# A change to a kernel

A Trainium2 kernel in raw Bass. Each change is traced through the code before it is run; then its result is given, and at the end why.

## The inputs

From the reference program:

~~~python
kernel_name = 'mk_gps_d4_gnn_r8_b511d7'
~~~

The reference program's inputs, by name, type and shape:

~~~text
x: float32 [512, 768]
src: int32 [8704]
dst: int32 [8704]
edge_attr_256: float32 [8704, 256]
edge_type_3: int32 [8704]
edge_type_4: int32 [8704]
L0_gnn_Wn: float32 [768, 768]
L0_gnn_bn: float32 [768]
L0_gnn_We: float32 [768, 256]
L0_gnn_be: float32 [768]
L0_gnn_W1: float32 [3, 768, 1536]
L0_gnn_b1: float32 [3, 768]
L0_gnn_ln_g: float32 [3, 768]
L0_gnn_ln_b: float32 [3, 768]
L0_gnn_W2: float32 [3, 768, 768]
L0_gnn_b2: float32 [3, 768]
L0_gnn_Wqkv: float32 [2304, 768]
L0_gnn_bqkv: float32 [2304]
L0_gnn_Wo: float32 [768, 768]
L0_gnn_bo: float32 [768]
L0_mix_qkv_w: float32 [2304, 768]
L0_mix_qkv_b: float32 [2304]
L0_mix_proj_w: float32 [768, 768]
L0_mix_proj_b: float32 [768]
L0_mix_rf: float32 [256, 96]
L0_ffn_Ws: float32 [768, 8]
L0_ffn_bs: float32 [8]
L0_ffn_W1: float32 [8, 768, 384]
L0_ffn_b1: float32 [8, 384]
L0_ffn_W2: float32 [8, 384, 768]
L0_ffn_b2: float32 [8, 768]
L1_gnn_W1: float32 [3, 768, 768]
L1_gnn_q1: float32 [768, 4]
L1_gnn_k1: float32 [768, 4]
L1_gnn_b1: float32 [768]
L1_gnn_W2: float32 [3, 768, 768]
L1_gnn_q2: float32 [768, 1]
L1_gnn_k2: float32 [768, 1]
L1_gnn_b2: float32 [768]
L1_mix_W_qkv: float32 [768, 2304]
L1_mix_W_proj: float32 [768, 768]
L1_mix_b_proj: float32 [768]
L1_mix_gamma: float32 [768]
L1_mix_beta: float32 [768]
L1_mix_random_features: float32 [256, 64]
L1_ffn_in_weight: float32 [384, 768]
L1_ffn_in_bias: float32 [384]
L1_ffn_out_weight: float32 [384, 768]
L2_gnn_W1: float32 [4, 768, 768]
L2_gnn_root1: float32 [768, 768]
L2_gnn_b1: float32 [768]
L2_gnn_W2: float32 [4, 768, 768]
L2_gnn_root2: float32 [768, 768]
L2_gnn_b2: float32 [768]
L2_gnn_W3: float32 [4, 768, 768]
L2_gnn_root3: float32 [768, 768]
L2_gnn_b3: float32 [768]
L2_mix_w_qkv: float32 [768, 2304]
L2_mix_w_proj: float32 [768, 768]
L2_mix_b_proj: float32 [768]
L2_ffn_Wg: float32 [768, 8]
L2_ffn_W1: float32 [8, 768, 384]
L2_ffn_b1: float32 [8, 384]
L2_ffn_W2: float32 [8, 384, 768]
L2_ffn_b2: float32 [8, 768]
L3_gnn_W_fc: float32 [64, 64]
L3_gnn_attn_l: float32 [12, 64]
L3_gnn_attn_r: float32 [12, 64]
L3_gnn_W_res: float32 [64, 64]
L3_mix_w_qkv: float32 [768, 2304]
L3_mix_w_proj: float32 [768, 768]
L3_mix_b_proj: float32 [768]
L3_ffn_gate_weight: float32 [16, 768]
L3_ffn_Wg: float32 [16, 3072, 768]
L3_ffn_Wu: float32 [16, 3072, 768]
L3_ffn_Wd: float32 [16, 768, 3072]
L3_ffn_Ws_g: float32 [1536, 768]
L3_ffn_Ws_u: float32 [1536, 768]
L3_ffn_Ws_d: float32 [768, 1536]
~~~

## The kernel

This version passes the check below. Parts that the changes do not touch are left out, as marked.

~~~python
import numpy as np
import concourse.bass as bass
from concourse import mybir
from contextlib import ExitStack, contextmanager
N, D, P = 512, 768, 128
E, EC = 8704, 8704 // 128
KC, NT = D // P, N // P
H8, D8 = 8, 96
M_RF = 256
SLOT, RING = 1024, 6
NB = 4
ME, MF = 8, 384
BLOCK, OVER = 64, 7
BLOCKS = ME + OVER
SETS = -(-BLOCKS // 2)
# ... lines 16 to 22 left out
NPAIR = NE // 2
FB, FC = FX // 512, FX // P
XSLOT, XRING = KC * 512, 6
SHARED = 1536
SHARED_UP, SHARED_DOWN, SRING = 425, 449, 8
UNITS, SHARED_FIRST = 18, 16
DOWN = [[0, 1], [2], [3, 4], [5], [6, 7], [8], [9, 10], [11]]
REL3, REL4 = 3, 4
# ... lines 31 to 51 left out
    at, out = 0, {}
# ... lines 53 to 56 left out
class Tally:
    around = None
    def __init__(self, sem, known):
        self.sem, self.known, self.found = sem, dict(known), known
        self.n, self.loop, self.final = 0, None, bool(known)
    def tick(self, label=None):
        self.n += 1
        if label is not None:
            self.found[label] = (self.n, self.loop[0] if self.loop else None)
        return 1
    def now(self, ahead=0):
        if not self.loop:
            return self.n + ahead
        name, it = self.loop
        return it * self.known.get(("step", name), 1) + (self.n + ahead)
    def at(self, label, back=0):
        n, name = self.known[label] if self.final else (1, None)
        if name is None:
            return n
        step, times = self.known[("step", name)], self.known[("times", name)]
        if Tally.around and Tally.around[0] == name:
            return Tally.around[1] * step + (n - back * step)
        return n + (times - 1) * step
def program(nc, io, tables):
    f32, bf16, f16, i32 = mybir.dt.float32, mybir.dt.bfloat16, mybir.dt.float16, mybir.dt.int32
    ALU, ACT, AX = mybir.AluOpType, mybir.ActivationFunctionType, mybir.AxisListType
    ctx = ExitStack()
    with ctx:
# ... lines 85 to 89 left out
        CNT, A_, B_, C_, D_, XN_, T_, QK_, PQ_, XT_, WR_, E_, F_, END = (
            0, 32, 44, 56, 68, 80, 92, 108, 116, 124, 136, 160, 172, 184)
        mem_at = -(-nc.sbuf_base // 32) * 32
        mem = sb("mem", [P, END * KB])
        f32r = mybir.dt.float32r
        def rounded(name, kb, shape, rows=P):
            return nc.alloc_sbuf_tensor_at(name, [rows] + list(shape), f32r, offset=mem_at + int(kb * 1024))
        def area(kb, a, b, c=None, rows=P):
            size = a * b * (c or 1)
            v = mem[0:rows, int(kb * KB):int(kb * KB) + size]
            if c is None:
                return v.rearrange("p (a b) -> p a b", a=a)
            return v.rearrange("p (a b c) -> p a b c", a=a, b=b)
        def chunks(kb, n=KC):
            return area(kb, n, N)
        def tokens(kb):
            return area(kb, NT, D)
        def heads96(kb):
            return area(kb, H8, N, rows=D8)
        cnt = [area(CNT + 8 * r, NT, N) for r in range(4)]
        XT, XN = chunks(XT_), chunks(XN_)
# ... lines 111 to 152 left out
        bias_parts = area(E_ + 4.5, 3, BIAS // 2, rows=2 * ME).bitcast(bf16)
        moe_y = [area(A_ + 45, 1, D)[:, 0, :], area(E_ + 9, 1, D)[:, 0, :]]
        logit_rows = area(PQ_ + 6, 1, N, rows=ME)[:, 0, :]
        zeros = area(F_ + 4, 1, D)[:, 0, :]
        weights_g = [area(CNT + 8, NT, N), area(CNT + 16, NT, N), area(CNT + 24, NT, N), area(E_ + 12, NT, N)]
        x_ring = area(0, XRING, XSLOT)
        shared_hidden = area(72, 4, N)
        shared_ring = area(E_, SRING, D)
        x_rows = tokens(T_)
        place = [area(QK_ - 4, NT, P), area(QK_ - 2, NT, P)]
        place_t, x_out = area(QK_, 2, N), area(QK_ + 4, 1, D)[:, 0, :]
# ... lines 164 to 171 left out
        ident, ones = sb("ident", [P, P]), sb("ones", [P, P])
        EV = sb("EV", [P, 2, N])
        mean, rstd = sb("mean", [P, N]), sb("rstd", [P, N])
        diag = [buf[:, :].rearrange("p (t d) -> p t d", t=NT) for buf in (mean, rstd)]
# ... lines 176 to 184 stand in the diff
            sb(n, [P, 1]) for n in ("eps_col", "shift_col", "round_col", "unround_col", "warm_col"))
        one_row, shift_row, shift_high_row = sb("one_row", [1, P], bf16), sb("shift_row", [1, N], bf16), sb("shift_high_row", [1, N], bf16)
        down8 = sb("down8", [P, ME])
        key_of = sb("key_of", [96, 24], bf16)
# ... lines 189 to 194 left out
        over_f, over_i = sb("over_f", [1, 4, OVER]), sb("over_i", [1, 3, OVER], i32)
        slot_i = sb("slot_i", [P, NT], i32)
# ... lines 197 to 203 left out
                 ("bank_full", "bank_free", "tile_free", "x_tile_free", "agg_done", "act_done", "dve_done", "pool_done")}
        bank_full, bank_free, tile_free, x_tile_free, agg_done, act_done, dve_done, pool_done = (tally[n] for n in tally)
# ... lines 206 to 210 left out
        onehot_ready, onehot_used = sem("onehot_ready"), sem("onehot_used")
        spilled = [sem(f"spilled{r}") for r in range(REL4 + 1)]
# ... lines 213 to 216 left out
        zeros_out, bias_out = sem("zeros_out"), sem("bias_out")
        inverse_out, inverse_in, large_in = sem("inverse_out"), sem("inverse_in"), sem("large_in")
# ... lines 219 to 227 left out
        def col(name, i, rows=P):
# ... lines 229 to 232 left out
        def bank_at(label):
            return bank[(bank_free.known.get(label, (1, None))[0] - 1) % NB]
        @contextmanager
        def loop(eng, name, times, mine):
# ... lines 237 to 242 left out
            for t, start in zip(mine, starts):
                step = t.n - start
# ... lines 245 to 277 left out
        def _(sp):
# ... lines 279 to 283 left out
            def place_of(n):
                layer, at = divmod(n - 2 * KC, 3 * KC + 2)
# ... lines 286 to 319 left out
                        sp.wait_ge(bank_full.sem, bank_full.at((tag, "rows", KC - 1)))
# ... lines 321 to 345 left out
        def _(pool):
# ... lines 347 to 376 left out
            nc.gpsimd.tensor_copy(pair_rows[:, :].rearrange("p (e r) -> p e r", e=2),
                                  pair_of[:, :].rearrange("p (e a) -> p e a", a=1).to_broadcast([6, 2, BLOCK])).then_inc(
# ... lines 379 to 383 left out
            for p in range(SETS):
                pool.dma_start(by_slot[p * P:(p + 1) * P, :], zeros).then_inc(zeros_out, 16)
            for name, shape in SMALL:
                pool.dma_start(small[name][tuple(slice(None) for _ in shape)], io[name]).then_inc(small_in, 16)
            for by_dst, by_src, heads in LOGITS:
                for j, name in enumerate((by_dst, by_src)):
                    if heads == 1:
                        pool.dma_start(logit_w[1][:, j, :], io[name].rearrange("p k a -> p (k a)")).then_inc(small_in, 16)
                    else:
                        pool.dma_start(logit_w[heads][:, :, j * heads:(j + 1) * heads], io[name]).then_inc(small_in, 16)
# ... lines 394 to 397 left out
            nc.gpsimd.memset(small["rf1"][64:128, 0, :], -0.5).then_inc(pool_done.sem, pool_done.tick("rf1_upper"))
            pool.wait_ge(pool_done.sem, pool_done.at("rf1_upper"))
            nc.gpsimd.memset(small["rf1"][0:64, 1, :], -0.5).then_inc(pool_done.sem, pool_done.tick("norm_rows"))
            pool.wait_ge(pool_done.sem, pool_done.at("norm_rows"))
# ... lines 402 to 417 stand in the diff
                step(scalars, at[:, 0, 1:2], at[:, 1, 1:2], -1.0, beyond - 1.0, ALU.mult, ALU.add)
                step(scalars, at[:, 0, 0:1], at[:, 1, 1:2], 0.0, None, ALU.is_gt)
                step(tensors, at[:, 2, 1:2], at[:, 0, 0:1], at[:, 0, 1:2], ALU.mult)
                def whole_part(to, of, size):
                    step(scalars, at[:, to, :], at[:, of, :], 1.0 / size, -(size - 1) / 2 / size, ALU.mult, ALU.add)
                    step(scalars, at[:, to, :], at[:, to, :], ROUND, None, ALU.add)
                    step(scalars, at[:, to, :], at[:, to, :], -ROUND, None, ALU.add)
                def combine(to, a, by, b):
                    step(scalars, at[:, 7, :], at[:, a, :], by, None, ALU.mult)
                    step(tensors, at[:, to, :], at[:, 7, :], at[:, b, :], ALU.add)
                whole_part(3, 2, N)
                combine(4, 3, -float(N), 2)
                whole_part(5, 3, NT)
                combine(6, 5, -float(NT), 3)
                combine(5, 6, float(P), 5)
                whole_part(6, 4, P)
                combine(6, 6, float(N - P * NT * N), 5)
                combine(6, 4, float(NT * N), 6)
                for n in range(3):
# ... lines 437 to 465 stand in the diff
            def moe(tag):
                nth = 1 + (tag == "moe2")
                pool.wait_ge(dve_done.sem, dve_done.at((tag, "slots")))
                pool.wait_ge(bank_free.sem, bank_free.at((tag, "rows", KC - 1)))
                for t in range(NT):
                    pool.indirect_dma_start(out=by_slot, out_offset=bass.IndirectOffsetOnAxis(ap=slot_i[:, t:t + 1], axis=0),
                                            in_=moe_rows[:, t, :], in_offset=None).then_inc(rows_out, 16)
                pool.wait_ge(rows_out, 16 * NT * nth)
                for n, (start, stop) in ((1, (1, 4)), (2, (4, SETS))):
                    pool.dma_start(slot_rows[n // 2][:, start % 4:(stop - 1) % 4 + 1, :],
                                   by_slot[start * P:stop * P, :].rearrange("(q s) d -> s q d", s=P)).then_inc(slots_in[n], 16)
                for p in range(SETS - 1):
                    pool.wait_ge(dve_done.sem, dve_done.at((tag, "y", p, 1)))
                    pool.dma_start(y_by_slot[p * P:p * P + P, :], moe_y[p % 2]).then_inc(y_out[p % 2], 16)
                for n, done in enumerate(y_out):
                    pool.wait_ge(done, 16 * (SETS // 2 - n) * nth)
                pool.wait_ge(y_last, 16 * nth)
                for t in range(NT):
                    pool.indirect_dma_start(out=moe_rows[:, t, :], out_offset=None, in_=y_by_slot,
                                            in_offset=bass.IndirectOffsetOnAxis(ap=slot_i[:, t:t + 1], axis=0)).then_inc(y_in[t], 16)
# ... lines 486 to 493 left out
            for part in range(2):
# ... lines 495 to 497 left out
                nc.gpsimd.tensor_tensor(left, bias_left, bias_parts[:, part, :], ALU.subtract).then_inc(
# ... lines 499 to 503 left out
            pool.wait_ge(zeros_out, 16 * SETS)
# ... lines 505 to 510 left out
            for r in range(REL4):
                pool.dma_start(cnt[r], io["scratch"][r]).then_inc(reloaded[0], 16)
            pool.dma_start(late_inverse.rearrange("p r n -> p (r n)"), inverse_rows.to_broadcast([P, REL4 * N])).then_inc(inverse_in, 16)
            pool.wait_ge(dve_done.sem, dve_done.at(("routb_x", KC - 1)))
            pool.dma_start(cnt[0], io["scratch"][REL4]).then_inc(reloaded[1], 16)
            moe("moe2")
            pool.wait_ge(dve_done.sem, dve_done.at(("xy", KC - 1)))
            for n, (c, kind) in enumerate(shared_tiles):
# ... lines 519 to 521 left out
                to = shared_ring[:, n % SRING, :]
# ... lines 523 to 529 left out
        def _(pe):
# ... lines 531 to 540 left out
            def open_bank():
                if bank_full.loop or bank_full.n >= NB:
                    pe.wait_ge(bank_free.sem, bank_full.now(1 - NB))
                return bank[bank_full.n % NB]
            def group(out, pairs, last=True):
                pairs = list(pairs)
                for n, (lhsT, rhs) in enumerate(pairs):
                    end = n == len(pairs) - 1
                    ins = mm(out, lhsT, rhs, n == 0, end, last and end)
                return ins
# ... lines 551 to 555 left out
                    value = it * (16 * (tile_free.known.get(("step", name), RING) // RING)) + value
# ... lines 557 to 564 left out
            def linear(label, n_out, tiles, moving, ready=None, width=P, extra=None, squares_of=None):
                total = sum(n for n, _ in tiles) + (extra is not None)
                for m in range(n_out):
                    out = open_bank()[0:width, :]
                    k = 0
                    for n, rows in tiles:
                        slot = take_tile()
                        for j in range(n):
                            if m == 0 and ready:
                                ready(k)
                            k += 1
                            ins = mm(out, ring[0:rows, slot, j * width:(j + 1) * width], moving(k - 1),
                                     k == 1, k == total, k == total)
                        if k < total - (extra is not None):
                            state["pending"] = tile_free
                    if extra is not None:
                        ins = mm(out, ring[0:ME, slot, KC * P:KC * P + P], extra, False, True, True)
                    state["pending"] = tile_free
                    ins.then_inc(bank_full.sem, bank_full.tick((label, m)))
                    if m == 1 and squares_of:
                        pe.wait_ge(dve_done.sem, dve_done.at((squares_of, "sq_part")))
                        mm(bank[6][:, :], ones[:, :], mean[:, :], last=True).then_inc(
                            agg_done.sem, agg_done.tick((squares_of, "var")))
            def to_tokens(label, source, ready=None):
                blocks = [(t, m) for t in range(NT) for m in range(KC)]
                for n in range(KC):
                    out = open_bank()
                    for j, (t, m) in enumerate(blocks[4 * n:4 * n + 4]):
                        if ready and t == 0:
                            ready(m)
                        ins = mm(out[:, j * P:(j + 1) * P], source[:, m, t * P:(t + 1) * P], None, last=j == 3, transpose=True)
                    ins.then_inc(bank_full.sem, bank_full.tick((label, n)))
# ... lines 597 to 630 left out
                    v1_steps(v1_at + 3, v1_at + 2 * KC)
                for k in range(FILL if label == "lny" else 0):
                    mm(bank[5][:, :], ones[:, :], sq[:, k, :])
            def after(what, label, back=0):
# ... lines 635 to 645 stand in the diff
            pe.wait_ge(x_in, 16)
            pe.wait_ge(pool_done.sem, pool_done.at("consts"))
            for n in range(BATCHES):
                pe.wait_ge(onehot_ready, 4 * n + 4)
                for b in range(4):
# ... lines 651 to 655 left out
                    ins.then_inc(onehot_used, 1)
# ... lines 657 to 660 left out
            for p in range(len(PACKED)):
                for g, (start, stop) in enumerate(GROUPS):
                    n = len(GROUPS) * p + g
                    banks = bank[:4] if n % 2 == 0 else bank[4:]
                    if n >= 2:
                        pe.wait_ge(act_done.sem, act_done.at(("group", n - 2)))
# ... lines 667 to 673 left out
                    for chunk in range(start, stop):
                        done = EC * p + chunk
                        a, b = onehot_a[:, done % AHEAD, :], onehot_b[:, done % AHEAD, :]
                        pe.wait_ge(onehot_ready, EC + done + 1)
                        for c in range(NT):
                            ins = nc.tensor.matmul(banks[c][:, :], a[:, c * P:(c + 1) * P], b, start=False, stop=chunk == stop - 1)
                        ins.then_inc(onehot_used, 1)
            pe.wait_ge(act_done.sem, act_done.at(("group", len(GROUPS) * len(PACKED) - 2)))
# ... lines 682 to 696 left out
            def softmax_attention():
                linear("v0", KC, WHOLE, of(chunks(A_)), lambda k: pe.wait_ge(dve_done.sem, dve_done.at(("nodes_2", k))))
# ... lines 699 to 791 left out
                    ins.then_inc(bank_full.sem, bank_full.tick((tag, "rows", n)))
# ... lines 793 to 1006 left out
            def elu_attention():
                linear("v4", KC, WHOLE, of(centred), lambda k: pe.wait_ge(dve_done.sem, dve_done.at(("ln4", "d", k))), squares_of="ln4")
# ... lines 1009 to 1035 left out
                linear("proj2", KC, WHOLE, of(chunks(A_)), after(dve_done, "e_att"))
            def rgcn_layer(tag, ready):
                g = [chunks(a) for a in (A_, B_, C_, D_)]
# ... lines 1039 to 1046 left out
                for r in range(REL4):
                    for m in range(KC):
                        out = open_bank()
                        ins = group(out[:, :], [(rows[:, t, m * P:(m + 1) * P], count_bits[r][:, t, :]) for rows in row_bits for t in range(NT)])
                        ins.then_inc(bank_full.sem, bank_full.tick(((tag, "agg", r), m)))
                linear((tag, "out"), KC, WHOLE * 5, lambda k: XN[:, k, :] if k < KC else g[k // KC - 1][:, k % KC, :],
                       lambda k: pe.wait_ge(dve_done.sem, dve_done.at(((tag, "agg_x"), k // KC - 1))) if k >= KC and k % KC == 0 else None)
            linear("nodes0", KC, WHOLE, x_n, after(dve_done, "ln0"))
# ... lines 1055 to 1068 stand in the diff
            performer96()
            experts_of_one("moe0", "ln1", "proj0_x", small["L0_Ws"], small["L0_bs"])
            norm_sums("ln2", XT, after(dve_done, "moe0_x"), added=False)
            performer64()
            rgat(RGAT1, x_n, WHOLE, None)
            rgat(RGAT2, of(rgat1_out), WHOLE, lambda k: pe.wait_ge(dve_done.sem, dve_done.at(("rgat1", "elu", k))))
            norm_sums("ln3", XT, after(dve_done, "rgat2_x"))
            linear("f1_up", MF // P, WHOLE, of(centred), lambda k: pe.wait_ge(dve_done.sem, dve_done.at(("ln3", "d", k))), squares_of="ln3")
            linear("f1_down", KC, [(3, P)], of(chunks(A_)), after(act_done, "f1_hidden"))
# ... lines 1078 to 1085 left out
            def graph_attention():
                ft_t, ft_rows = chunks(B_), tokens(A_)
# ... lines 1088 to 1104 left out
                def aggregated(m):
# ... lines 1106 to 1112 left out
                    ins.then_inc(bank_full.sem, bank_full.tick((tag, "agg", m)))
# ... lines 1114 to 1270 left out
        def _(act):
            ev_reader = [None, None]
            def filled():
                return bank[bank_free.n % NB]
            def linear(label, n_out, dst, func=ACT.Identity, bias=None, width=P, scale=1.0, before=None):
                for m in range(n_out):
                    act.wait_ge(bank_full.sem, bank_free.now(1))
                    src = filled()
                    if before:
                        before(m)
                    how = {} if bias is None else {"bias": bias(m)}
                    nc.scalar.activation(dst(m), src[0:width, :], func, scale=scale, **how).then_inc(
                            bank_free.sem, bank_free.tick((label, m)))
# ... lines 1284 to 1297 left out
            def to_tokens(label, dst):
                flat = dst.rearrange("p t f -> p (t f)")
                for n in range(KC):
                    act.wait_ge(bank_full.sem, bank_free.now(1))
                    nc.scalar.activation(flat[:, n * 4 * P:(n + 1) * 4 * P], filled()[:, :], ACT.Identity).then_inc(
                        bank_free.sem, bank_free.tick((label, n)))
# ... lines 1304 to 1313 left out
            def of(dst):
                return lambda m: dst[:, m, :]
# ... lines 1316 to 1345 left out
            def packed_counts(p, g):
                n = len(GROUPS) * p + g
                banks = bank[:4] if n % 2 == 0 else bank[4:]
                total, high = (first_sum[p], first_high[p]) if g == 0 else (late_sum, late_high)
# ... lines 1350 to 1354 left out
                        act_done.sem, act_done.tick(("rounded", n)))
                    nc.scalar.activation(total[:, c, :], banks[c][:, :], ACT.Identity, bias=shift_col[:, :]).then_inc(
                        act_done.sem, act_done.tick(("group", n)))
                act.wait_ge(act_done.sem, act_done.at(("rounded", n)))
# ... lines 1359 to 1377 left out
                act.wait_ge(pool_done.sem, pool_done.at("large"))
# ... lines 1379 to 1456 left out
            def experts_of_one(tag, ln, func):
                def rows(n):
                    flat = moe_rows.rearrange("p t f -> p (t f)")
                    act.wait_ge(bank_full.sem, bank_free.now(1))
                    nc.scalar.activation(flat[:, n * 4 * P:(n + 1) * 4 * P], filled()[:, :], ACT.Identity).then_inc(
                        bank_free.sem, bank_free.tick((tag, "rows", n)))
# ... lines 1463 to 1584 left out
            def rgat(which):
# ... lines 1586 to 1603 left out
                for h in range(heads):
# ... lines 1605 to 1619 left out
                    if tag == "rgat1":
                        for j, (m, part) in enumerate(PIECES[h]):
                            act.wait_ge(dve_done.sem, dve_done.at((tag, "low", h, j)))
                            nc.scalar.activation(EV[part, j, :], EV[part, j, :], ACT.Exp).then_inc(
                                act_done.sem, act_done.tick((tag, "elu_exp", h, j)))
                if tag == "rgat2":
                    for m in range(KC):
# ... lines 1627 to 1629 left out
                        nc.scalar.activation(EV[:, m % 2, :], src[:, :], ACT.Identity).then_inc(
                                bank_free.sem, bank_free.tick((tag, "out", m)))
            def elu_attention():
# ... lines 1633 to 1642 left out
                for p in range(KC):
# ... lines 1644 to 1658 left out
                    nc.scalar.activation(chunks(A_)[:, p, :], filled()[:, :], ACT.Identity).then_inc(
# ... lines 1660 to 1663 left out
                    nc.scalar.activation(EV[:, p % 2, :], src[:, :], ACT.Identity).then_inc(
                            bank_free.sem, bank_free.tick(("e_out", p, 1)))
                residual("proj2", bias_of("L2_mix_b_proj"))
            def rgcn_layer(tag, layer):
# ... lines 1668 to 1671 left out
                    bank_free.tick(((tag, "tok"), m))
                for r in range(REL4):
                    for m in range(KC):
                        bank_free.tick(((tag, "agg", r), m))
# ... lines 1676 to 1687 stand in the diff
                    act.wait_ge(dve_done.sem, dve_done.at(("lnh_%d" % layer, m)))
                    nc.scalar.activation(chunks(B_)[:, m, :], chunks(B_)[:, m, :], ACT.Relu, bias=col("L0_gnn_ln_b", layer * KC + m), scale=col("L0_gnn_ln_g", layer * KC + m)).then_inc(
                            act_done.sem, act_done.tick(("relu0_%d" % layer, m)))
                for m in (2 * layer, 2 * layer + 1):
# ... lines 1692 to 1694 left out
                linear("w2_%d" % layer, KC, of(chunks(C_)), bias=lambda m: col("L0_gnn_b2", layer * KC + m))
# ... lines 1696 to 1705 left out
            def f1_hidden(m):
                act.wait_ge(dve_done.sem, dve_done.at(("f1_up_x", m)))
                h = chunks(A_)[:, m, :]
# ... lines 1709 to 1721 left out
            def graph_attention():
# ... lines 1723 to 1732 left out
                def aggregated(m):
                    act.wait_ge(bank_full.sem, bank_free.now(1))
                    nc.scalar.activation(chunks(D_)[:, m, :], filled()[:, :], ACT.Identity).then_inc(
                        bank_free.sem, bank_free.tick((tag, "agg", m)))
                    act.wait_ge(bank_full.sem, bank_free.now(1))
                    ev_free(m % 2, ("gat_x", m))
                    nc.scalar.activation(EV[:, m % 2, :], filled()[:, :], ACT.Identity).then_inc(
# ... lines 1740 to 1858 left out
        def _(dve):
# ... lines 1860 to 1902 left out
                            dve_done.sem, dve_done.tick((label + "_x", m)))
# ... lines 1904 to 1925 left out
            def flat(x):
                return x.rearrange("p a f -> p (a f)")
            for n in range(BATCHES):
                bits = feat_bits[n % 3]
# ... lines 1930 to 1953 left out
            def low_part(total, high, n):
                dve.wait_ge(act_done.sem, act_done.at(("high", n)))
                v.scalar_tensor_tensor(total, high, -float(PACK), total, ALU.mult, ALU.add).then_inc(
# ... lines 1957 to 1967 left out
            def all_counts(p, step):
                low, high = fresh[2 * p], fresh[2 * p + 1]
                dve.wait_ge(dve_done.sem, dve_done.at(("unpacked", p)))
                if p == 0:
                    v.tensor_tensor(cnt[3], low, high, ALU.add).then_inc(dve_done.sem, dve_done.tick("count_half"))
                elif step == 0:
                    v.tensor_tensor(cnt[3], cnt[3], low, ALU.add).then_inc(dve_done.sem, dve_done.tick("count_most"))
                else:
                    dve.wait_ge(dve_done.sem, dve_done.at("count_most"))
                    v.tensor_tensor(cnt[3], cnt[3], high, ALU.add).then_inc(dve_done.sem, dve_done.tick("count_all"))
            for p in range(len(PACKED)):
                a, b_ = (0, 1) if p < 2 else (1, 0)
                for c in range(EC):
                    done = EC * p + c
                    dve.wait_ge(onehot_used, EC + max(0, done + 1 - AHEAD))
# ... lines 1983 to 1991 left out
            for r in range(REL4):
                dve.wait_ge(bank_free.sem, bank_free.at(("degree", r)))
                if r == 0:
                    v.tensor_copy(EV[:, 1, :], inverse_degree[:, r, :]).then_inc(dve_done.sem, dve_done.tick())
                else:
                    v.tensor_tensor(EV[:, 1, :], EV[:, 1, :], inverse_degree[:, r, :], ALU.add).then_inc(dve_done.sem, dve_done.tick())
# ... lines 1998 to 2011 stand in the diff
            dve.wait_ge(cols_in, 16)
            def softmax_attention():
                s = float(D8) ** -0.5
                for h in range(H8):
                    for t in range(NT):
                        dve.wait_ge(bank_full.sem, bank_full.at(("scores", h, t)))
                        j = bank_full.at(("scores", h, t)) - 1
                        v.reduce_max(stat[:, t:t + 1], bank[j % NB][:, :], axis=AX.X).then_inc(dve_done.sem, dve_done.tick())
# ... lines 2020 to 2029 left out
                for m in range(KC):
                    dve.wait_ge(bank_free.sem, bank_free.at(("wo", m)))
                    v.tensor_tensor(EV[:, m % 2, :], EV[:, m % 2, :], chunks(A_)[:, m, :], ALU.add).then_inc(
                            dve_done.sem, dve_done.tick())
                    dve.wait_ge(dve_done.sem, dve_done.now())
                    v.tensor_tensor(XT[:, m, :], XT[:, m, :], EV[:, m % 2, :], ALU.add).then_inc(
# ... lines 2036 to 2056 left out
            def experts_of_one(tag, ln):
# ... lines 2058 to 2062 left out
                top, total = stat[:, 0:NT], stat[:, 8:8 + NT]
# ... lines 2064 to 2160 left out
                    v.tensor_tensor(XT[:, m, :], XT[:, m, :], bank[m][:, :], ALU.add).then_inc(dve_done.sem, dve_done.tick((tag + "_x", m)))
# ... lines 2162 to 2199 left out
            def edge_weights(tag, h, relations, eps_add, at):
                z = stat[:, at + 24:at + 24 + 3 * NT].rearrange("p (t r) -> p t r", t=NT)
                total, inverse = stat[:, at + 36:at + 36 + NT], stat[:, at + 40:at + 40 + NT]
# ... lines 2203 to 2241 left out
            def rgat(which):
# ... lines 2243 to 2253 left out
                for h in range(heads):
# ... lines 2255 to 2257 left out
                    if tag == "rgat1":
# ... lines 2259 to 2264 left out
                        for j, (m, part) in enumerate(PIECES[h]):
                            bias = cols[part, cols_at["L1_gnn_b1"] + m:cols_at["L1_gnn_b1"] + m + 1]
                            v.tensor_scalar(EV[part, j, :], rgat1_out[part, m, :], bias, 0.0, ALU.add, ALU.min).then_inc(
# ... lines 2268 to 2273 left out
                        for j, (m, part) in enumerate(PIECES[h]):
                            x = rgat1_out[part, m, :]
                            dve.wait_ge(act_done.sem, act_done.at((tag, "elu_exp", h, j)))
                            v.scalar_tensor_tensor(x, EV[part, j, :], -1.0, x, ALU.add, ALU.add).then_inc(
                                dve_done.sem, dve_done.tick((tag, "elu", m)))
            def elu_attention():
                def queries_and_keys(p):
                    own = qk[p % 2]
                    for j, name in enumerate(("eq", "ek")):
# ... lines 2283 to 2290 left out
                for p in range(KC):
# ... lines 2292 to 2294 left out
                    divide(chunks(A_)[:, p, :], EV[:, p % 2, :], ("e_att", p))
                    if p == 0:
                        dve.wait_ge(reloaded[0], 16 * REL4)
                    if p < REL4:
                        v.tensor_copy(count_bits[p][:, :, :], cnt[p]).then_inc(dve_done.sem, dve_done.tick("count_bits"))
                residual("proj2")
            for j, name in enumerate(("L0_mix_bq", "L0_mix_bk")):
# ... lines 2302 to 2324 stand in the diff
                norm("lnh_%d" % n, chunks(B_), chunks(B_))
                for m in range(KC):
                    dve.wait_ge(bank_free.sem, bank_free.at(("w2_%d" % n, m)))
                    v.tensor_tensor(chunks(A_)[:, m, :], chunks(A_)[:, m, :], chunks(C_)[:, m, :], ALU.add).then_inc(
# ... lines 2329 to 2334 left out
            times_rstd("v2_x", chunks(D_), KC, "v2")
            performer64()
            dve.wait_ge(pool_done.sem, pool_done.at("counts"))
# ... lines 2338 to 2343 left out
            for m in range(KC):
                dve.wait_ge(bank_free.sem, bank_free.at(("rgat2", "out", m)))
                v.tensor_tensor(EV[:, m % 2, :], EV[:, m % 2, :], z_row[:, 0, :], ALU.mult).then_inc(dve_done.sem, dve_done.tick())
                dve.wait_ge(dve_done.sem, dve_done.now())
                v.scalar_tensor_tensor(XT[:, m, :], EV[:, m % 2, :], col("L1_gnn_b2", m), XT[:, m, :], ALU.add, ALU.add).then_inc(
# ... lines 2349 to 2352 left out
            times_rstd("f1_up_x", chunks(A_), MF // P, "f1_up")
# ... lines 2354 to 2356 left out
            times_rstd("v4_x", chunks(D_), KC, "v4")
            elu_attention()
            dve.wait_ge(pool_done.sem, pool_done.at("large"))
            v.tensor_copy(large_bits[:, :, :], large_count[:, :, :]).then_inc(dve_done.sem, dve_done.tick())
            dve.wait_ge(dve_done.sem, dve_done.now())
            v.tensor_tensor(large_count[:, :, :], large_count[:, :, :], large_bits[:, :, :], ALU.subtract).then_inc(dve_done.sem, dve_done.tick())
            dve.wait_ge(dve_done.sem, dve_done.now())
# ... lines 2364 to 2370 stand in the diff
                    dve.wait_ge(act_done.sem, act_done.at(((tag, "first"), m)))
                    v.tensor_tensor(row_bits[1][:, :, own], bank_at(((tag, "tok"), m))[:, :].rearrange("p (t f) -> p t f", t=NT),
                                    row_bits[0][:, :, own], ALU.subtract).then_inc(bank_free.sem, 1)
                for r in range(REL4):
                    whole = chunks((A_, B_, C_, D_)[r])
                    for m in range(KC):
                        dve.wait_ge(bank_full.sem, bank_full.at(((tag, "agg", r), m)))
                        v.tensor_tensor(whole[:, m, :], bank_at(((tag, "agg", r), m))[:, :], late_inverse[:, r, :], ALU.mult).then_inc(bank_free.sem, 1)
                    dve.wait_ge(bank_free.sem, bank_free.at(((tag, "agg", r), KC - 1)))
                    for e in range(2):
                        to, of = whole[:, :, bass.ds(large_to[e], 1)], XN[:, :, bass.ds(large_from[e], 1)]
                        v.scalar_tensor_tensor(to, of, large_count[:, e, r:r + 1], to, ALU.mult, ALU.add).then_inc(
                            dve_done.sem, dve_done.tick(((tag, "agg_x"), r)))
                        dve.wait_ge(dve_done.sem, dve_done.now())
            with loop(dve, "rgcn", 2, (dve_done,)):
                aggregates("rgcn")
                dve.wait_ge(bank_free.sem, bank_free.at((("rgcn", "out"), KC - 1)))
                for m in range(KC):
                    v.tensor_copy(XN[:, m, :], chunks(T_)[:, m, :]).then_inc(dve_done.sem, dve_done.tick((("rgcn", "x"), m)))
# ... lines 2390 to 2392 left out
            def graph_attention():
                tag, heads, relations = GAT
                def joined(m):
                    x = chunks(D_)[:, m, :]
                    dve.wait_ge(bank_free.sem, bank_free.at((tag, "z", m)))
                    v.tensor_tensor(x, x, EV[:, m % 2, :], ALU.mult).then_inc(dve_done.sem, dve_done.tick())
                    dve.wait_ge(dve_done.sem, dve_done.now())
                    v.tensor_tensor(x, x, chunks(C_)[:, m, :], ALU.add).then_inc(dve_done.sem, dve_done.tick())
# ... lines 2401 to 2528 left out
    return np.concatenate(per, axis=1).reshape(-1, P, SLOT)
# ... lines 2530 to 2578 left out
def expert_tiles(a):
    flat = np.empty((NPAIR, 36, P, XSLOT), np.float32)
# ... lines 2581 to 2587 left out
def column_table(a):
    bq = a["L0_gnn_bqkv"].reshape(3, D)
    mq = a["L0_mix_qkv_b"].reshape(3, D)
    own = {"L0_gnn_bq": bq[0], "L0_gnn_bk": bq[1], "L0_gnn_bv": bq[2], "L0_mix_bq": mq[0], "L0_mix_bk": mq[1],
           "L0_mix_bv": mq[2], "L2_gnn_b": np.concatenate([a["L2_gnn_b" + l] for l in "123"])}
    starts, total = column_starts()
# ... lines 2594 to 2608 left out
def kernel(**inputs):
# ... lines 2610 to 2628 left out
    for _ in range(2):
        nc = bacc.Bacc("TRN2", target_bir_lowering=False, num_devices=1)
        io = {k: nc.dram_tensor("in_" + k, v.shape, mybir.dt.from_np(v.dtype), kind="ExternalInput").ap()
              for k, v in arrays.items()}
        io["scratch"] = nc.dram_tensor("scratch", (REL4 + 1, P, NT, N), mybir.dt.float32, kind="Internal").ap()
        io["out"] = nc.dram_tensor("out", (P, KC, N), mybir.dt.float32, kind="ExternalOutput").ap()
# ... lines 2635 to 2639 left out
~~~

## The check

Each version is built for the chip and then run in the instruction-level simulator with its race detector on. The run must end, and the outputs must be finite and agree with the reference within bounds. A version can fail by a data race, a semaphore race, a deadlock, NaN or inf, wrong values, a read of memory that it has not written, or a refusal by the build. The simulator fills memory that was never written with NaN and refuses most reads of bytes that still belong to an earlier tile.

## Change 1, to the kernel above

~~~diff
--- before.py
+++ after.py
@@ -176,9 +176,14 @@
         inverse_degree, late_inverse = area(QK_ + 4, REL4, N), area(F_, REL4, N)
         count_bits = [rounded(f"count_bits{r}", CNT + 8 * r, (NT, N)) for r in range(REL4)]
         row_bits = [rounded("row_first", T_, (NT, D)), rounded("row_rest", E_, (NT, D))]
-        large_i, large_code, large_mark = area(T_ + 12, 1, NT * N)[:, 0, :].bitcast(i32), area(E_, 1, NT * N)[:, 0, :], area(T_ + 12, 1, NT * N)[:, 0, :]
+        large_i, large_code, large_mark = area(D_, 1, NT * N)[:, 0, :].bitcast(i32), area(F_ + 4, 1, NT * N)[:, 0, :], area(D_, 1, NT * N)[:, 0, :]
+        large_found = area(QK_, 1, 2 * REL4, rows=1)[:, 0, :]
+        total_bits = rounded("total_bits", CNT + 24, (NT, N))
+        node_bits = [rounded("node_first", B_, (NT * D,)), rounded("node_rest", T_, (NT * D,))]
+        large_total_bits = rounded("large_total_bits", QK_ + 1, (2,))
         place_of_large = sb("place_of_large", [P, 8, 2])
         large_at = sb("large_at", [P, 3, 2], i32)
+        large_total = place_of_large[:, 0, :]
         large_count, large_inverse = sb("large_count", [P, 2, REL4]), sb("large_inverse", [P, 2, REL4])
         large_bits = rounded("large_bits", QK_, (2, REL4))
         eps_col, shift_col, round_col, unround_col, warm_col = (
@@ -402,16 +407,20 @@
             def step(op, *args):
                 op(*args).then_inc(pool_done.sem, pool_done.tick())
                 pool.wait_ge(pool_done.sem, pool_done.now())
-            def large_counts():
-                scalars, tensors, at = nc.gpsimd.tensor_scalar, nc.gpsimd.tensor_tensor, place_of_large
-                beyond = float(P * NT * N + 1)
+            scalars, tensors, at = nc.gpsimd.tensor_scalar, nc.gpsimd.tensor_tensor, place_of_large
+            beyond = float(P * NT * N + 1)
+            def place_codes():
+                pool.wait_ge(onehot_used, EC)
+                pool.wait_ge(zeros_out, 16 * SETS)
                 nc.gpsimd.iota(large_i, pattern=[[1, NT * N]], base=1, channel_multiplier=NT * N).then_inc(pool_done.sem, pool_done.tick())
                 pool.wait_ge(pool_done.sem, pool_done.now())
                 step(nc.gpsimd.tensor_copy, large_code, large_i)
+            def large_marks():
                 step(scalars, large_mark, cnt[2].rearrange("p t n -> p (t n)"), EXACT, None, ALU.is_gt)
                 step(tensors, large_code, large_mark, large_code, ALU.mult)
                 step(scalars, large_mark, large_mark, beyond, None, ALU.mult)
                 tensors(large_mark, large_mark, large_code, ALU.subtract).then_inc(pool_done.sem, pool_done.tick("large_marks"))
+            def large_counts():
                 pool.wait_ge(dve_done.sem, dve_done.at("large_top"))
                 step(nc.gpsimd.partition_all_reduce, at[:, 1, :], at[:, 0, :], P, bass.bass_isa.ReduceOp.max)
                 step(scalars, at[:, 2, 0:1], at[:, 1, 0:1], -1.0, 0.0, ALU.add, ALU.max)
@@ -437,29 +446,34 @@
                     step(nc.gpsimd.tensor_copy, large_at[:, n, :], at[:, 4 + n, :])
                 for e in range(2):
                     flat = pool.value_load(large_at[0:1, 2, e:e + 1], min_val=0, max_val=P * NT * N - 1)
-                    pool.dma_start(large_mark[0:1, REL4 * e:REL4 * e + REL4], io["scratch"][0:REL4].rearrange("r p t n -> (p t n) r")[bass.ds(flat, 1), :],
+                    pool.dma_start(large_found[0:1, REL4 * e:REL4 * e + REL4], io["scratch"][0:REL4].rearrange("r p t n -> (p t n) r")[bass.ds(flat, 1), :],
                                    allow_slow_non_contiguous=True).then_inc(large_in, 16)
+                step(tensors, at[:, 3, 0:1], at[:, 2, 0:1], at[:, 2, 1:2], ALU.subtract)
+                step(scalars, at[:, 3, 0:1], at[:, 3, 0:1], 1.0, None, ALU.min)
+                pool.wait_ge(large_in, 32)
+                nc.gpsimd.partition_broadcast(large_count[:, :, :].rearrange("p e r -> p (e r)"), large_found[0:1, 0:2 * REL4], P).then_inc(
+                    pool_done.sem, pool_done.tick("large_count"))
+            def large_inverses():
                 pool.wait_ge(dve_done.sem, dve_done.at("inverse_degree"))
                 pool.dma_start(inverse_rows, inverse_degree[0:1, :, :].rearrange("p r n -> p (r n)")).then_inc(inverse_out, 16)
                 for e in range(2):
                     node = pool.value_load(large_at[0:1, 1, e:e + 1], min_val=0, max_val=N - 1)
                     step(nc.gpsimd.tensor_copy, large_inverse[:, e, :], inverse_degree[:, :, bass.ds(node, 1)].rearrange("p r a -> p (r a)"))
-                step(tensors, at[:, 7, 0:1], at[:, 2, 0:1], at[:, 2, 1:2], ALU.subtract)
-                step(scalars, at[:, 7, 0:1], at[:, 7, 0:1], 1.0, None, ALU.min)
-                step(tensors, large_inverse[:, 1, :], large_inverse[:, 1, :], at[:, 7, 0:1].to_broadcast([P, REL4]), ALU.mult)
-                pool.wait_ge(large_in, 32)
                 pool.wait_ge(inverse_out, 16)
-                nc.gpsimd.partition_broadcast(large_count[:, :, :].rearrange("p e r -> p (e r)"), large_mark[0:1, 0:2 * REL4], P).then_inc(pool_done.sem, pool_done.tick("large"))
-                pool.wait_ge(pool_done.sem, pool_done.at("large"))
+                tensors(large_inverse[:, 1, :], large_inverse[:, 1, :], at[:, 3, 0:1].to_broadcast([P, REL4]), ALU.mult).then_inc(
+                    pool_done.sem, pool_done.tick("large"))
+            place_codes()
             for r in range(REL4):
                 pool.wait_ge(dve_done.sem, dve_done.at(("unpacked", r // 2)))
                 pool.dma_start(io["scratch"][r], fresh[r]).then_inc(spilled[r], 16)
             pool.wait_ge(bank_free.sem, bank_free.at(("count_t", NT - 1)))
             pool.dma_start(io["scratch"][REL4], cnt[2]).then_inc(spilled[REL4], 16)
+            large_marks()
             for done in spilled:
                 pool.wait_ge(done, 16)
+            large_counts()
+            large_inverses()
             pool.wait_ge(dve_done.sem, dve_done.at(("unpacked", 2)))
-            large_counts()
             nc.gpsimd.tensor_tensor(cnt[2], cnt[2], cnt[0], ALU.subtract).then_inc(pool_done.sem, pool_done.tick("count_rest"))
             pool.wait_ge(pool_done.sem, pool_done.at("count_rest"))
             nc.gpsimd.tensor_tensor(cnt[2], cnt[2], cnt[1], ALU.subtract).then_inc(pool_done.sem, pool_done.tick("counts"))
@@ -635,11 +649,6 @@
                 return lambda k: pe.wait_ge(what.sem, what.at((label, k), back))
             def all_of(what, label, n=KC):
                 pe.wait_ge(what.sem, what.at((label, n - 1)))
-            def aggregate(label, node_rows, counts):
-                for m in range(KC):
-                    out = open_bank()
-                    ins = group(out[:, :], [(node_rows[:, t, m * P:(m + 1) * P], counts[:, t, :]) for t in range(NT)])
-                    ins.then_inc(bank_full.sem, bank_full.tick((label, m)))
             x_n = lambda k: XN[:, k, :]
             of = lambda source: (lambda k: source[:, k, :])
             WHOLE, BY96 = [(KC, P)], [(H8, D8)]
@@ -1055,14 +1064,18 @@
             linear("edge_part", KC, [(2, P)], of(edge_sum_t), lambda k: pe.wait_ge(act_done.sem, act_done.at(("edge_sum_t", k))))
             for k in range(KC):
                 pe.wait_ge(bank_free.sem, bank_free.at(("nodes0", k)))
-            pe.wait_ge(dve_done.sem, dve_done.at("counts_looped"))
+            pe.wait_ge(dve_done.sem, dve_done.at("total_bits"))
+            node_rows = [bits[:, :].rearrange("p (t f) -> p t f", t=NT) for bits in node_bits]
             for n in range(3):
                 tok, agg, hidden, relu = (("%s_%d" % (name, n)) for name in ("tok0", "agg0", "h0", "relu0"))
                 to_tokens(tok, chunks(A_), after(dve_done, "nodes_%d" % (n - 1)) if n else None)
                 all_of(bank_free, tok)
-                aggregate(agg, tokens(B_), cnt[3])
+                for m in range(KC):
+                    out = open_bank()
+                    ins = group(out[:, :], [(rows[:, t, m * P:(m + 1) * P], total_bits[:, t, :]) for rows in node_rows for t in range(NT)])
+                    ins.then_inc(bank_full.sem, bank_full.tick((agg, m)))
                 linear(hidden, KC, WHOLE * 2, lambda k: (chunks(A_) if k < KC else chunks(C_))[:, k % KC, :],
-                       lambda k: pe.wait_ge(dve_done.sem, dve_done.at((agg + "_sum", k - KC))) if k >= KC else None)
+                       lambda k: pe.wait_ge(dve_done.sem, dve_done.at(agg + "_x")) if k == KC else None)
                 norm_sums("lnh_%d" % n, chunks(B_), after(bank_free, hidden), v1_at=2 * KC * n)
                 linear("w2_%d" % n, KC, WHOLE, of(chunks(B_)), after(act_done, relu))
             softmax_attention()
@@ -1676,12 +1689,18 @@
                 if layer is not None:
                     linear((tag, "out"), KC, of(chunks(T_)), ACT.Relu, lambda m: col("L2_gnn_b", layer * KC + m))
             linear("nodes0", KC, of(chunks(A_)), bias=bias_of("L0_gnn_bn"))
+            act.wait_ge(dve_done.sem, dve_done.at("large_top"))
             linear("edge_part", KC, of(chunks(D_)))
             for done in spilled:
                 act.wait_ge(done, 16)
             for layer in range(3):
-                to_tokens("tok0_%d" % layer, tokens(B_))
-                linear("agg0_%d" % layer, KC, of(chunks(C_)))
+                for n in range(KC):
+                    act.wait_ge(bank_full.sem, bank_free.now(1))
+                    nc.scalar.activation(node_bits[0][:, n * N:(n + 1) * N], filled()[:, :], ACT.Identity).then_inc(
+                        act_done.sem, act_done.tick(("node_first", layer, n)))
+                    bank_free.tick(("tok0_%d" % layer, n))
+                for m in range(KC):
+                    bank_free.tick(("agg0_%d" % layer, m))
                 linear("h0_%d" % layer, KC, of(chunks(B_)), bias=lambda m: col("L0_gnn_b1", layer * KC + m))
                 norm("lnh_%d" % layer, chunks(B_))
                 for m in range(KC):
@@ -1998,14 +2017,7 @@
                 dve.wait_ge(dve_done.sem, dve_done.now())
             dve.wait_ge(dve_done.sem, dve_done.now())
             dve.wait_ge(bank_free.sem, bank_free.at(("count_t", NT - 1)))
-            for c in range(NT):
-                own = slice(c * P, (c + 1) * P)
-                v.tensor_tensor(EV[:, 0, own], ident[:, :], EV[:, 1, own], ALU.mult).then_inc(dve_done.sem, dve_done.tick())
-            dve.wait_ge(dve_done.sem, dve_done.now())
-            for c in range(NT):
-                own = slice(c * P, (c + 1) * P)
-                v.tensor_tensor(cnt[3][:, c, own], cnt[3][:, c, own], EV[:, 0, own], ALU.add).then_inc(
-                        dve_done.sem, dve_done.tick("counts_looped"))
+            v.tensor_copy(total_bits[:, :, :], cnt[3]).then_inc(dve_done.sem, dve_done.tick("total_bits"))
             for step in range(3):
                 unpacked(2, step)
             dve.wait_ge(dve_done.sem, dve_done.now())
@@ -2302,23 +2314,50 @@
                 at = cols_at[name]
                 v.tensor_scalar(stat[0:D8, 32 + 8 * j:40 + 8 * j], cols[0:D8, at:at + H8], float(D8) ** -0.5, None, ALU.mult).then_inc(
                         dve_done.sem, dve_done.tick("scaled_bias"))
+            dve.wait_ge(pool_done.sem, pool_done.at("large_marks"))
+            for e, marks in enumerate((large_code, large_mark)):
+                v.reduce_max(place_of_large[:, 0, e:e + 1], marks, axis=AX.X).then_inc(dve_done.sem, dve_done.tick("large_top"))
             for m in range(KC):
                 dve.wait_ge(bank_free.sem, bank_free.at(("edge_part", m)))
                 v.scalar_tensor_tensor(chunks(D_)[:, m, :], EV[:, 1, :], col("L0_gnn_be", m), chunks(D_)[:, m, :],
                                             ALU.mult, ALU.add).then_inc(dve_done.sem, dve_done.tick())
             dve.wait_ge(dve_done.sem, dve_done.now())
             for n in range(3):
+                if n == 0:
+                    dve.wait_ge(spilled[REL4 - 1], 16)
+                for j in range(KC):
+                    own = slice(j * N, (j + 1) * N)
+                    dve.wait_ge(act_done.sem, act_done.at(("node_first", n, j)))
+                    v.tensor_tensor(node_bits[1][:, own], bank_at(("tok0_%d" % n, j))[:, :], node_bits[0][:, own], ALU.subtract).then_inc(bank_free.sem, 1)
+                nodes, total = chunks(A_), chunks(C_)
                 for m in range(KC):
-                    dve.wait_ge(bank_free.sem, bank_free.at(("agg0_%d" % n, m)))
-                    v.tensor_tensor(chunks(C_)[:, m, :], chunks(C_)[:, m, :], chunks(D_)[:, m, :], ALU.add).then_inc(
-                            dve_done.sem, dve_done.tick(("agg0_%d_sum" % n, m)))
+                    v.tensor_tensor(total[:, m, :], nodes[:, m, :], EV[:, 1, :], ALU.mult).then_inc(dve_done.sem, dve_done.tick())
+                    dve.wait_ge(dve_done.sem, dve_done.now())
+                    v.tensor_tensor(total[:, m, :], total[:, m, :], chunks(D_)[:, m, :], ALU.add).then_inc(dve_done.sem, dve_done.tick())
+                    dve.wait_ge(bank_full.sem, bank_full.at(("agg0_%d" % n, m)))
+                    dve.wait_ge(dve_done.sem, dve_done.now())
+                    v.tensor_tensor(total[:, m, :], bank_at(("agg0_%d" % n, m))[:, :], total[:, m, :], ALU.add).then_inc(bank_free.sem, 1)
+                if n == 0:
+                    dve.wait_ge(pool_done.sem, pool_done.at("large_count"))
+                    v.reduce_sum(large_total, large_count[:, :, :], axis=AX.X).then_inc(dve_done.sem, dve_done.tick())
+                    dve.wait_ge(dve_done.sem, dve_done.now())
+                    v.tensor_copy(large_total_bits[:, :], large_total).then_inc(dve_done.sem, dve_done.tick())
+                    dve.wait_ge(dve_done.sem, dve_done.now())
+                    v.tensor_tensor(large_total, large_total, large_total_bits[:, :], ALU.subtract).then_inc(dve_done.sem, dve_done.tick())
+                    dve.wait_ge(dve_done.sem, dve_done.now())
+                    large_from, large_to = ([dve.value_load(large_at[0:1, w, e:e + 1], min_val=0, max_val=N - 1) for e in range(2)] for w in range(2))
+                    v.tensor_tensor(large_total[:, 1:2], large_total[:, 1:2], place_of_large[:, 3, 0:1], ALU.mult).then_inc(dve_done.sem, dve_done.tick())
+                    dve.wait_ge(dve_done.sem, dve_done.now())
+                dve.wait_ge(bank_free.sem, bank_free.at(("agg0_%d" % n, KC - 1)))
+                for e in range(2):
+                    to, of = total[:, :, bass.ds(large_to[e], 1)], nodes[:, :, bass.ds(large_from[e], 1)]
+                    v.scalar_tensor_tensor(to, of, large_total[:, e:e + 1], to, ALU.mult, ALU.add).then_inc(
+                        dve_done.sem, dve_done.tick("agg0_%d_x" % n))
+                    dve.wait_ge(dve_done.sem, dve_done.now())
                 if n == 0:
                     v.tensor_scalar(inverse_degree, inverse_degree, 1.0, None, ALU.max).then_inc(dve_done.sem, dve_done.tick())
                     dve.wait_ge(dve_done.sem, dve_done.now())
                     v.reciprocal(inverse_degree, inverse_degree).then_inc(dve_done.sem, dve_done.tick("inverse_degree"))
-                    dve.wait_ge(pool_done.sem, pool_done.at("large_marks"))
-                    for e, marks in enumerate((large_code, large_mark)):
-                        v.reduce_max(place_of_large[:, 0, e:e + 1], marks, axis=AX.X).then_inc(dve_done.sem, dve_done.tick("large_top"))
                 for m in range(KC - 1):
                     dve.wait_ge(bank_free.sem, bank_free.at(("h0_%d" % n, m)))
                     add_up("lnh_%d" % n, chunks(B_), m)
@@ -2364,7 +2403,6 @@
             v.tensor_tensor(large_count[:, :, :], large_count[:, :, :], large_inverse[:, :, :], ALU.mult).then_inc(dve_done.sem, dve_done.tick())
             dve.wait_ge(dve_done.sem, dve_done.now())
             dve.wait_ge(inverse_in, 16)
-            large_from, large_to = ([dve.value_load(large_at[0:1, n, e:e + 1], min_val=0, max_val=N - 1) for e in range(2)] for n in range(2))
             def aggregates(tag):
                 for m in range(KC):
                     own = slice(m * P, (m + 1) * P)
~~~

### Trace

1. The diff in order.
- Buffers: `large_i`/`large_mark` move from T_+12 to D_ (68 to 76 KB), and `large_code` from E_ to F_+4 (176 to 184 KB). New are `large_found` (108 KB, partition 0), `total_bits` on cnt[3] (24 to 32), `node_bits` on B_ (44 to 56) and T_ (92 to 104), `large_total_bits` at 109 KB, and `large_total` as row 0 of `place_of_large`.
- Pool: `large_counts` becomes `place_codes`, `large_marks`, `large_counts` and `large_inverses`. A `large_count` label is added.
- PE: `aggregate` goes. The layers use two rounded row terms against `total_bits`.
- ACT: it waits for `large_top` before `edge_part` and writes only `node_bits[0]`. Bare `bank_free` ticks cover tok and agg.
- DVE: the diagonal addition goes and a rounded copy comes. `large_top` moves up. The tok rest, the aggregate sum, the self-loop product and the large-count correction are done per layer. `large_from`/`large_to` load earlier.

2. Space. The aliases all lie inside `mem`, which ends at 184 KB. `node_bits` is 3072 × 4 = 12288 B, exactly B_, and it takes 12 of T_'s 16 KB. `large_code` takes 2048 × 4 = 8192 B and ends at 184 KB. Nothing grows.

3. Does `large_code` overwrite `zeros` (176 to 179 KB) while DMAs still read it? `place_codes` begins with `pool.wait_ge(zeros_out, 16 * SETS)`, the full count, and SETS DMAs each add 16. That closes it. For D_, `pool.wait_ge(onehot_used, EC)` holds until the feature phase has been consumed. What the packed-count phase keeps in D_ or F_ is in left-out lines.

4. Does D_ get its edge sums before the marks are read? ACT has `act.wait_ge(dve_done.sem, dve_done.at("large_top"))` before `linear("edge_part", ...)`. DVE's `large_top` reads both mark arrays after `large_marks`. The four scalings of D_ on DVE follow `bank_free` of `edge_part`. The order holds.

5. Is there a cycle? Pool reaches `large_marks` after unpacked 0 and 1 and `count_t`, all issued by DVE and ACT before their new waits. DVE then produces `large_top`, which frees ACT and Pool's `large_counts`. Pool sends `large_count` without needing `inverse_degree`. DVE waits for `large_count` in layer 0 and only then makes `inverse_degree`, which `large_inverses` awaits. Had the wait for `inverse_degree` stayed ahead of the broadcast there would be a cycle; the new order avoids it.

6. Layer 0 tokens, trip j=0: PE fills a bank, ACT rounds it into `node_bits[0]` and ticks act_done. DVE waits for `("node_first", 0, 0)`, subtracts and increments `bank_free` by 1. Trips 3 and 5 match. ACT ticks KC for tok and KC for agg without instructions, and DVE supplies 6 + 6 increments, so the totals agree. `bank_at` takes (n-1)%4 from the same label as PE's n%4.

7. Can increments of `bank_free` from ACT and DVE mix? DVE's tok increments come after `node_first`, which ACT issues after `edge_part`. ACT's first h0 increment needs h0's bank, whose matmul waits for `agg + "_x"` at k == KC. That is ticked after `bank_free.at(agg, KC-1)`. In layer 1, tok again waits for ACT's act_done, after w2. The two writers alternate in order.

8. Readers of `node_bits`: PE does `all_of(bank_free, tok)`, and DVE's last tok increment implies both terms are written. h0 then overwrites B_ only after its own bank is full. TensorE matmuls complete in program order, so the agg reads are over. `node_bits[1]` is rewritten in layer 1 after PE's tok matmuls of layer 1, later than agg of layer 0. For T_'s first write, DVE waits for `spilled[REL4 - 1]` and, through ACT's `for done in spilled`, for all of them.

9. `total_bits` copies cnt[3] onto itself after `count_t` is freed, so the transposes have read it. Source and destination addresses are equal, so a two-port mode does no harm. `("total_bits")` is awaited by PE. The later `unpacked(2, ...)` targets `cnt[0]` and `cnt[1]`, with left-out details.

10. Self loops: formerly ident × degree sat in the count diagonal. Now `total = nodes * EV[:, 1, :]`, plus D_, plus the bank. For destination n, the diagonal product was nodes[n] × degree[n], so the algebra agrees. EV[:, 1, :] must now live through layers 1 and 2, where before it was read only ahead of the loop. Whether `norm`, `add_up` or the v1 evacuation touches EV half 1 is in left-out lines. The printed loop lines write only A_, B_ and C_, so no overwrite is shown.

11. Large entries. The flat place in transposed cnt[2] gives column in at[4] and row in at[5], and at[6] is the transposed flat index. `large_at[0]` is therefore the source and `large_at[1]` the destination; the DVE uses `[large_to]` and `[large_from]` in that sense. The sum over four relations is the total count. Subtracting the f32r copy leaves exactly what `total_bits` dropped. A duplicate is cancelled by at[3] = min(top difference, 1).

12. Is at[3] free? Its last use is inside `combine(6, 5, -float(NT), 3)` and earlier; the new steps come after. Row 0, used as `large_total`, was last read in Pool steps before `large_count`, and DVE waits for that label. `large_found` is filled by two DMAs, and `pool.wait_ge(large_in, 32)` precedes the broadcast.

13. The removed `pool.wait_ge(..."large")`: the multiply ticking `large` is followed by `count_rest` with no wait. They touch different memory. The Trainium skill's GPSIMD engine reference says each Q7 core starts N+1 after finishing its share of N, and completion needs all eight. N therefore completes first and the tick values keep their meaning. The multiply's operands were produced under `step` waits.

14. `inverse_degree` (112 to 120 KB) is read by Pool up to `large`. ACT still waits for `large` later, and `inverse_out` is awaited before that tick. `large_bits` and `large_total_bits` do not overlap, at 108 and 109 KB.

15. DVE hazards on C_: the w2 output was added into A_ earlier, and PE's tok waits for `nodes_{n-1}`, so DVE's product comes after. Inside m, each dependent operation follows `dve_done.now()`. The correction waits for the last `bank_free`. The second e waits after the first, so an equal destination adds up properly. Operands take one PSUM input each, which is legal, and Pool touches none.

16. Names: `to, of` become locals of the DVE body, and no printed DVE line calls `of` as a helper. `counts_looped` and `aggregate` have no printed user left.

17. Weighing: no fault is found in the printed lines. The riskiest new access is the layer 1 and 2 read of EV[:, 1, :], supported only by the printed loop writing elsewhere. Next is `node_bits[1]` on T_, closed by the spill waits and `all_of(bank_free, tok)`. The forecast is a pass, with the residual risk in wrong values or a race through hidden users of EV, T_, D_ or F_.

Verdict before the run: it passes the check (chance of passing: 73 in 100).

### Result

The version passed the check. It also gave the right result on a Trainium2 chip.

## Why change 1 passed

A near version failed with a data race:

~~~text
RaceCondition: Single-core race (core 0)
WRITE(mem) without proper synchronization with prior op WRITE(mem) which is DVE instruction #547, but this WRITE is only synchronized with DVE instructions through #546. The current op is SDMA packets on SWDGE queue 0 (qPoolDynamic) engines 0,1,2,3,4,5,6,7,8,9,10,11,12,13,14,15 (#27 on engine 0).
[cut]
~~~

From that version to this one:

~~~diff
--- before.py
+++ after.py
@@ -178,4 +178,5 @@
         row_bits = [rounded("row_first", T_, (NT, D)), rounded("row_rest", E_, (NT, D))]
         large_i, large_code, large_mark = area(D_, 1, NT * N)[:, 0, :].bitcast(i32), area(F_ + 4, 1, NT * N)[:, 0, :], area(D_, 1, NT * N)[:, 0, :]
+        large_found = area(QK_, 1, 2 * REL4, rows=1)[:, 0, :]
         total_bits = rounded("total_bits", CNT + 24, (NT, N))
         node_bits = [rounded("node_first", B_, (NT * D,)), rounded("node_rest", T_, (NT * D,))]
@@ -446,10 +447,10 @@
                 for e in range(2):
                     flat = pool.value_load(large_at[0:1, 2, e:e + 1], min_val=0, max_val=P * NT * N - 1)
-                    pool.dma_start(large_mark[0:1, REL4 * e:REL4 * e + REL4], io["scratch"][0:REL4].rearrange("r p t n -> (p t n) r")[bass.ds(flat, 1), :],
+                    pool.dma_start(large_found[0:1, REL4 * e:REL4 * e + REL4], io["scratch"][0:REL4].rearrange("r p t n -> (p t n) r")[bass.ds(flat, 1), :],
                                    allow_slow_non_contiguous=True).then_inc(large_in, 16)
                 step(tensors, at[:, 3, 0:1], at[:, 2, 0:1], at[:, 2, 1:2], ALU.subtract)
                 step(scalars, at[:, 3, 0:1], at[:, 3, 0:1], 1.0, None, ALU.min)
                 pool.wait_ge(large_in, 32)
-                nc.gpsimd.partition_broadcast(large_count[:, :, :].rearrange("p e r -> p (e r)"), large_mark[0:1, 0:2 * REL4], P).then_inc(
+                nc.gpsimd.partition_broadcast(large_count[:, :, :].rearrange("p e r -> p (e r)"), large_found[0:1, 0:2 * REL4], P).then_inc(
                     pool_done.sem, pool_done.tick("large_count"))
             def large_inverses():
~~~

The most fragile place is D_. `large_mark` sits there until DVE's `large_top` reductions have read it. Then `act.wait_ge(dve_done.sem, dve_done.at("large_top"))` lets ACT fill D_ with `edge_part`, and DVE scales it.

Pool's `large_counts` waits for that same `large_top`, so nothing orders its later DMAs against the new contents of D_. The near version sent those DMAs into `large_mark[0:1, ...]`. The message reports a SWDGE write to `mem` synchronized only through DVE #546 while #547 also writes. The second `large_top` reduction and the first D_ scaling are likely those two, though the message prints no operands. The copied counts could then spoil edge sums in partition 0, or be overwritten before the broadcast.

Here the destination is `large_found = area(QK_, 1, 2 * REL4, rows=1)`, 32 bytes at 108 KB. That is outside D_ (68 to 80 KB) and below `inverse_degree` at 112 KB, and `pool.wait_ge(large_in, 32)` precedes the broadcast. `large_bits` reuses QK_ only after DVE waits for `large`. In the kernel before the change, `large_mark` at T_+12 was not under `edge_part`.

The deciding rule comes from the code and the message: a wait covers only writes up to its tick. The DMA page adds that only the full completion count shows landed data.

The trace in hindsight. The forecast was right. Steps 4 and 12 came closest: step 4 ordered mark reads before `edge_part`, and step 12 closed `large_in`, but neither asked why the DMAs must stay out of D_.

Step 4's "four scalings of D_" is false: `range(KC)` gives 6. Step 10's "write only A_, B_ and C_" is false: `node_bits[1]` writes T_ too. Step 13's "followed by count_rest with no wait" is false: the wait for `("unpacked", 2)` stands between them.

Steps 3, 9 and 10 rested partly on left-out lines; the pass settles their doubts about D_, F_ and EV half 1 for the tested run.

To carry over. When scratch moves onto a buffer that is refilled after a given tick, check every later use of that scratch name, DMA destinations included, against the refill and not only the last read before the tick.
